# A change to a kernel

A Trainium2 kernel in Tile. Each change is traced through the code before it is run; then its result is given, and at the end why.

## The kernel

This version passes the check below.

~~~python
from contextlib import ExitStack
import concourse.bass as bass
import concourse.tile as tile
from concourse import mybir
from concourse.masks import make_identity
from concourse._compat import with_exitstack
F32 = mybir.dt.float32
BF16 = mybir.dt.bfloat16
I32 = mybir.dt.int32
U32 = mybir.dt.uint32
AF = mybir.ActivationFunctionType
ALU = mybir.AluOpType
AX = mybir.AxisListType
PSUM = bass.MemoryType.PSUM
DRAM = bass.MemoryType.DRAM
P = 128
TOP_K = 4
T = 128
LOG_T = 7
@with_exitstack
def adaln_ffn_kernel(
    ctx: ExitStack,
    tc: tile.TileContext,
    x: bass.AP,
    fside: bass.AP,
    cond: bass.AP,
    cond_wT: bass.AP,
    fc_bias: bass.AP,
    w_router: bass.AP,
    b_router: bass.AP,
    w1T: bass.AP,
    b1: bass.AP,
    w2T: bass.AP,
    b2: bass.AP,
    out: bass.AP,
):
    nc = tc.nc
    B, S, D = x.shape
    R = fside.shape[3]
    E = w_router.shape[1]
    H = w1T.shape[1]
    NC = S // P
    ND = D // P
    PB = S * TOP_K // T
    KEPT = 2
    WW = ND * P + 4 + D
    Q = 4
    CE = NC * E
    N = B * S
    NSLOT = E * N
    AHEAD = 22
    NT = B * PB + E - 1
    NTC = -(-(NT - AHEAD) // P)
    assert H == E * P and S == NC * P and D == ND * P and T == 1 << LOG_T and ND == NC == 4
    assert B % Q == 0 and B > 2 * Q and AHEAD <= min(P, Q * PB - (E - 1))
    x_v = x.rearrange("b (p c) d -> b p c d", c=NC)
    out_v = out.rearrange("b (p c) d -> b p c d", c=NC)
    const = ctx.enter_context(tc.tile_pool(name="const", bufs=1))
    dram = ctx.enter_context(tc.tile_pool(name="dram", bufs=1, space=DRAM))
    ps_t = ctx.enter_context(tc.tile_pool(name="ps_t", bufs=2, space=PSUM))
    ps_w = ctx.enter_context(tc.tile_pool(name="ps_w", bufs=2, space=PSUM))
    ps_m = ctx.enter_context(tc.tile_pool(name="ps_m", bufs=2, space=PSUM))
    ps_s = ctx.enter_context(tc.tile_pool(name="ps_s", bufs=2, space=PSUM))
    g_d = dram.tile([NSLOT, D], I32, name="g_d")
    y_d = dram.tile([NSLOT, D], I32, name="y_d")
    SYNC = mybir.DependencyInfo(mybir.DependencyClass.Sync, mybir.DependencyReason.DATA)
    def alone(ins):
        tc.declare_no_dep(ins.ins, group="put_g", reason="disjoint rows of the lists")
        tc.declare_no_dep(ins.ins, group="get_g", reason="the tiles that run ahead are full")
        tc.add_to_no_dep_group("put_g", ins.ins)
    small = ctx.enter_context(tc.tile_pool(name="small", bufs=2))
    vp = ctx.enter_context(tc.tile_pool(name="vp", bufs=2))
    gtp = ctx.enter_context(tc.tile_pool(name="gtp", bufs=5))
    xp = ctx.enter_context(tc.tile_pool(name="xp", bufs=KEPT))
    to_put = ExitStack()
    one = to_put.enter_context(tc.tile_pool(name="one", bufs=1, side="right"))
    gp = to_put.enter_context(tc.tile_pool(name="gp", bufs=2, side="right"))
    st1 = ExitStack()
    up = st1.enter_context(tc.tile_pool(name="up", bufs=1))
    wp = st1.enter_context(tc.tile_pool(name="wp", bufs=2))
    xs, vs = {}, {}
    def load(b):
        vs[b] = vp.tile([P, ND, R], F32, tag="v", name=f"v_{b}")
        nc.sync.dma_start(out=vs[b], in_=fside[b, 0].rearrange("(k p) r -> p k r", p=P))
        xs[b] = xp.tile([P, NC, D], F32, tag="x", name=f"x_{b}")
        nc.sync.dma_start(out=xs[b], in_=x_v[b])
    load(0)
    wc = const.tile([P, ND, D], F32, name="wc")
    nc.scalar.dma_start(out=wc, in_=cond_wT.rearrange("(k p) o -> p k o", p=P))
    fc_n = const.tile([ND, P], F32, name="fc_n")
    nc.gpsimd.dma_start(out=fc_n, in_=fc_bias.rearrange("(k p) -> k p", p=P))
    cond_n = const.tile([B, D], F32, name="cond_n")
    nc.gpsimd.dma_start(out=cond_n, in_=cond)
    wr = const.tile([P, ND, E], F32, name="wr")
    nc.gpsimd.dma_start(out=wr, in_=w_router.rearrange("(k p) e -> p k e", p=P))
    br = const.tile([P, E], F32, name="br")
    nc.gpsimd.dma_start(out=br, in_=b_router.partition_broadcast(P))
    b1_n = const.tile([E, P], F32, name="b1_n")
    nc.gpsimd.dma_start(out=b1_n, in_=b1.rearrange("(e p) -> e p", p=P))
    b2_b = const.tile([P, D], F32, name="b2_b")
    nc.gpsimd.dma_start(out=b2_b, in_=b2.partition_broadcast(P))
    if B > 1:
        load(1)
    wall = const.tile([P, E, WW], F32, name="wall")
    nc.gpsimd.memset(wall[:, :, ND * P : ND * P + 4], 0.0)
    w1_v = w1T.rearrange("(k p) h -> p k h", p=P)
    w2_v = w2T.rearrange("(e p) d -> p e d", p=P)
    def load_w(e):
        nc.sync.dma_start(
            out=wall[:, e, 0 : ND * P].rearrange("p (k j) -> p k j", j=P), in_=w1_v[:, :, e * P : (e + 1) * P]
        )
        nc.sync.dma_start(out=wall[:, e, ND * P + 4 : WW], in_=w2_v[:, e, :])
    ident = const.tile([P, P], F32, name="ident")
    make_identity(nc, ident)
    col_i = const.tile([P, P], I32, name="col_i")
    nc.gpsimd.iota(col_i, pattern=[[1, P]], base=0, channel_multiplier=0)
    row_i = const.tile([P, NTC], I32, name="row_i")
    nc.gpsimd.iota(row_i, pattern=[[P, NTC]], base=0, channel_multiplier=1)
    rest_i = const.tile([P, NTC], I32, name="rest_i")
    nc.gpsimd.iota(
        rest_i, pattern=[[-T * P, NTC]], base=NSLOT + (B * PB - AHEAD - 1) * T, channel_multiplier=-T
    )
    off_i = const.tile([P, E], I32, name="off_i")
    nc.gpsimd.iota(off_i, pattern=[[N, E]], base=0, channel_multiplier=0)
    col = const.tile([P, P], F32, name="col")
    nc.vector.tensor_copy(col, col_i)
    row = const.tile([P, NTC], F32, name="row")
    nc.vector.tensor_copy(row, row_i)
    upper = const.tile([P, P], BF16, name="upper")
    nc.vector.tensor_scalar(upper, col, row[:, 0:1], None, ALU.is_gt)
    ones = const.tile([P, P], BF16, name="ones")
    nc.vector.memset(ones, 1.0)
    ZB = 4
    zero = const.tile([P, ZB * D], F32, name="zero")
    nc.gpsimd.memset(zero, 0.0)
    def clear(i):
        nc.sync.dma_start(out=g_d[NSLOT - i * T : NSLOT - (i - 1) * T, :], in_=zero[:, 0:D].bitcast(I32))
    off = const.tile([P, E], F32, name="off")
    nc.vector.tensor_copy(off, off_i)
    free = const.tile([P, E], F32, name="free")
    nc.vector.tensor_copy(free, off_i)
    cum = const.tile([P, 1 + B * CE], F32, name="cum")
    nc.vector.memset(cum[:, 0:1], 0.0)
    first_q = const.tile([P, B * CE], F32, name="first_q")
    full = const.tile([P, E], F32, name="full")
    left = const.tile([P, E], F32, name="left")
    begun_by = const.tile([P, E], F32, name="begun_by")
    nc.vector.memset(begun_by, 0.0)
    row_t = [const.tile([P, 1], I32, name="row_a"), const.tile([P, NTC], I32, name="row_b")]
    blk_t = [const.tile([P, 1], I32, name="blk_a"), const.tile([P, NTC], I32, name="blk_b")]
    pt = ps_t.tile([P, 512], F32, tag="t", name="pt_fc")
    nc.tensor.transpose(pt[:, :ND], fc_n, ident[:ND, :ND])
    fcT = const.tile([P, ND], F32, name="fcT")
    nc.vector.tensor_copy(fcT, pt[:, :ND])
    pt = ps_t.tile([P, 512], F32, tag="t", name="pt_cond")
    for k in range(ND):
        nc.tensor.transpose(pt[:, k * B : (k + 1) * B], cond_n[:, k * P : (k + 1) * P], ident[:B, :B])
    biasT = const.tile([P, ND, B], F32, name="biasT")
    nc.vector.tensor_tensor(
        biasT,
        pt[:, : ND * B].rearrange("p (k b) -> p k b", b=B),
        fcT.unsqueeze(2).to_broadcast([P, ND, B]),
        ALU.add,
    )
    pt = ps_t.tile([P, 512], F32, tag="t", name="pt_b1")
    nc.tensor.transpose(pt[:, :E], b1_n, ident[:E, :E])
    nc.vector.tensor_copy(wall[:, :, ND * P], pt[:, :E])
    wes, xTs, gTs, grs, ohs, pres = {}, {}, {}, {}, {}, {}
    slot = const.tile([P, B, NC, TOP_K], I32, name="slot")
    uTs, uss, pls, pus = {}, {}, {}, {}
    RG = P // ND
    v4 = const.tile([P, ND, ND, RG], F32, name="v4")
    nc.gpsimd.memset(v4, 0.0)
    def spread_v(b):
        nc.scalar.copy(v4[:, :, :, 0:R], vs[b].unsqueeze(2).to_broadcast([P, ND, ND, R]))
    def turn_v(b):
        pu = ps_s.tile([P, ND, P], F32, tag="s", name=f"pu_{b}")
        for k in range(ND):
            nc.tensor.transpose(pu[:, k, :], v4[:, k].rearrange("p i r -> p (i r)"), ident)
        pus[b] = pu
    def weights(b):
        wes[b] = wp.tile([P, ND, D], F32, tag="we", name=f"we_{b}")
        pws = []
        for k in range(ND):
            pool, tag = ((ps_t, "t"), (ps_w, "w"))[k // 2]
            pws.append(pool.tile([P, D], F32, tag=tag, name=f"pw_{b}_{k}"))
            at = slice(k * RG, k * RG + R)
            nc.tensor.matmul(pws[k], lhsT=uTs[b][at, k * P : (k + 1) * P], rhs=uss[b][at, :], start=True, stop=True)
        for k in range(ND):
            nc.vector.tensor_tensor(wes[b][:, k, :], pws[k], wc[:, k, :], ALU.add)
    def turn_x(b, k):
        pt = ps_t.tile([P, NC, P], F32, tag="t", name=f"ptx_{b}_{k}")
        for c in range(NC):
            nc.tensor.transpose(pt[:, c, :], xs[b][:, c, k * P : (k + 1) * P], ident)
        t = wp.tile([P, S], F32, tag=f"xT{k}", name=f"xT_{b}_{k}")
        nc.vector.tensor_copy(t, pt.rearrange("p c t -> p (c t)"))
        xTs[b, k] = t
    pms = {}
    def cond_half(b, h):
        o = h // 2
        if h % 2 == 0:
            pms[o] = ps_m.tile([P, S], F32, tag="m", name=f"pc_{b}_{o}")
        for k in range(h % 2 * ND // 2, (h % 2 + 1) * ND // 2):
            ins = nc.tensor.matmul(
                pms[o], lhsT=wes[b][:, k, o * P : (o + 1) * P], rhs=xTs[b, k], start=(k == 0), stop=(k == ND - 1)
            )
        if h % 2:
            gelu(b, o, pms[o])
        return ins
    def gelu(b, o, pm):
        gTs[b, o] = gp.tile([P, S], F32, tag=f"g{o}", name=f"gT_{b}_{o}")
        nc.scalar.activation(gTs[b, o], pm, AF.Gelu, bias=biasT[:, o, b : b + 1])
    CG = P // ND
    wr_g = const.tile([P, ND, CG], F32, name="wr_g")
    nc.gpsimd.memset(wr_g, 0.0)
    nc.vector.tensor_copy(wr_g[:, :, 0:E], wr)
    pick4 = const.tile([P, E], F32, name="pick4")
    nc.vector.tensor_reduce(pick4, ident.rearrange("p (k e) -> p e k", e=CG)[:, 0:E, :], AX.X, ALU.add)
    parts = {}
    def logits_in(b):
        pa = ps_s.tile([P, S], F32, tag="s", name=f"pa_{b}")
        for k in range(ND):
            nc.tensor.matmul(
                pa[k * CG : (k + 1) * CG, :], lhsT=wr_g[:, k, :], rhs=gTs[b, k], start=True, stop=True,
            )
        parts[b] = one.tile([P, S], F32, tag="parts", name=f"parts_{b}")
        nc.scalar.copy(parts[b], pa)
    def logits(b):
        pls[b] = ps_s.tile([P, NC, E], F32, tag="s", name=f"pl_{b}")
        for c in range(NC):
            nc.tensor.matmul(pls[b][:, c, :], lhsT=parts[b][:, c * P : (c + 1) * P], rhs=pick4, start=True, stop=True)
    prs, exs = {}, {}
    def route_in(b):
        pr = one.tile([P, NC, E], F32, tag="pr", name=f"pr_{b}")
        nc.vector.tensor_tensor(pr, pls[b], br.unsqueeze(1).to_broadcast([P, NC, E]), ALU.add)
        mx = small.tile([P, NC], F32, tag="mx", name=f"mx_{b}")
        nc.vector.tensor_reduce(mx, pr, AX.X, ALU.max)
        nc.vector.tensor_tensor(pr, pr, mx.unsqueeze(2).to_broadcast([P, NC, E]), ALU.subtract)
        exs[b] = small.tile([P, NC, E], F32, tag="ex", name=f"ex_{b}")
        nc.scalar.activation(exs[b], pr, AF.Exp)
    def route(b):
        route_a(b)
        route_b(b)
        route_c(b)
    tis = {}
    def route_a(b):
        ex = exs[b]
        sm = small.tile([P, NC], F32, tag="sm", name=f"sm_{b}")
        nc.vector.tensor_reduce(sm, ex, AX.X, ALU.add)
        rs = small.tile([P, NC], F32, tag="rs", name=f"rs_{b}")
        nc.vector.reciprocal(rs, sm)
        nc.vector.tensor_tensor(ex, ex, rs.unsqueeze(2).to_broadcast([P, NC, E]), ALU.mult)
        top = small.tile([P, NC, 8], F32, tag="top", name=f"top_{b}")
        ti = tis[b] = small.tile([P, NC, 8], U32, tag="ti", name=f"ti_{b}")
        for c in range(NC):
            nc.vector.max(top[:, c, :], ex[:, c, :])
            nc.vector.max_index(ti[:, c, :], top[:, c, :], ex[:, c, :])
    def route_b(b):
        ti = tis[b]
        tf = small.tile([P, NC, TOP_K], F32, tag="tf", name=f"tf_{b}")
        nc.vector.tensor_copy(tf, ti[:, :, 0:TOP_K])
        oh = one.tile([P, NC, TOP_K, E], F32, tag="oh", name=f"oh_{b}")
        nc.vector.tensor_tensor(
            oh,
            tf.unsqueeze(3).to_broadcast([P, NC, TOP_K, E]),
            col[:, None, None, 0:E].to_broadcast([P, NC, TOP_K, E]),
            ALU.is_equal,
        )
        ohs[b] = oh
    def route_c(b):
        oh = ohs[b]
        mask = small.tile([P, NC, E], BF16, tag="mask", name=f"mask_{b}")
        with nc.allow_low_precision("counts of up to 4"):
            nc.vector.tensor_reduce(mask, oh.rearrange("p c j e -> p c e j"), AX.X, ALU.add)
        acc = small.tile([P, NC + 1, E], BF16, tag="acc", name=f"acc_{b}")
        nc.vector.memset(acc[:, 0, :], 0.0)
        for c in range(NC):
            nc.vector.tensor_tensor(acc[:, c + 1, :], acc[:, c, :], mask[:, c, :], ALU.add)
        ohs[b] = (oh, mask, acc)
    def turn_g(b, c):
        grs[b, c] = gp.tile([P, D], F32, tag=f"gr{c}", name=f"gr_{b}_{c}")
        pt = ps_t.tile([P, ND, P], F32, tag="t", name=f"ptg_{b}_{c}")
        for k in range(ND):
            nc.tensor.transpose(pt[:, k, :], gTs[b, k][:, c * P : (c + 1) * P], ident)
        if c % 2:
            nc.vector.tensor_copy(grs[b, c], pt.rearrange("p k f -> p (k f)"))
        else:
            nc.scalar.copy(grs[b, c], pt.rearrange("p k f -> p (k f)"))
    def count(q, ahead=False):
        n, at = Q * NC, Q * q * CE
        base = off if ahead else left
        v = first_q[:, at : at + n * E]
        w = v.rearrange("p (k e) -> p k e", e=E)
        nc.vector.tensor_tensor(
            w, lens[q].rearrange("p b c e -> p (b c) e"), base.unsqueeze(1).to_broadcast([P, n, E]), ALU.subtract
        )
        if ahead:
            nc.vector.tensor_tensor(w, w, full.unsqueeze(1).to_broadcast([P, n, E]), ALU.min)
        num = one.tile([P, n * E], I32, tag="num", name=f"num_{q}_{ahead}")
        nc.vector.tensor_scalar(num, v, float(T - 1), 0.0, ALU.add, ALU.max)
        nc.vector.tensor_scalar(num, num, LOG_T, None, ALU.logical_shift_right)
        has = one.tile([P, (n + 1) * E], F32, tag="has", name=f"has_{q}_{ahead}")
        nc.vector.tensor_copy(has[:, 0:E], begun_by)
        nc.vector.tensor_copy(has[:, E:], num)
        if not ahead:
            nc.vector.tensor_copy(begun_by, has[:, n * E :])
        nc.vector.tensor_tensor(v, has[:, E:], has[:, 0 : n * E], ALU.subtract)
        nc.vector.tensor_tensor_scan(
            cum[:, 1 + at : 1 + at + n * E], v, v, cum[:, at : at + 1], ALU.add, ALU.bypass
        )
        nc.vector.tensor_tensor(v, has[:, 0 : n * E], cum[:, at : at + n * E], ALU.subtract)
        nc.vector.tensor_scalar(v, v, float(T), None, ALU.mult)
        nc.vector.tensor_tensor(w, w, base.unsqueeze(1).to_broadcast([P, n, E]), ALU.add)
    def fill():
        fl = small.tile([P, E], F32, tag="fl", name="fl")
        nc.vector.tensor_tensor(fl, lens[0][:, Q - 1, NC - 1, :], off, ALU.subtract)
        fl_i = small.tile([P, E], I32, tag="fl_i", name="fl_i")
        nc.vector.tensor_copy(fl_i, fl)
        nc.vector.tensor_scalar(fl_i, fl_i, LOG_T, None, ALU.logical_shift_right)
        nc.vector.tensor_scalar(full, fl_i, float(T), None, ALU.mult)
    def take():
        n = Q * CE
        m = one.tile([P, (Q * NC + 1) * E], F32, tag="has", name="taken")
        nc.vector.tensor_scalar(m[:, 0 : n + 1], cum[:, 0 : n + 1], float(AHEAD), None, ALU.min)
        d = one.tile([P, Q * CE], F32, tag="own", name="taken_each")[:, 0:n]
        nc.vector.tensor_tensor(d, m[:, 1 : n + 1], m[:, 0:n], ALU.subtract)
        t = small.tile([P, E], F32, tag="fl", name="taken_list")
        nc.vector.tensor_reduce(t, d.rearrange("p (k e) -> p e k", e=E), AX.X, ALU.add)
        nc.vector.tensor_scalar(t, t, float(T), None, ALU.mult)
        nc.vector.tensor_tensor(left, off, t, ALU.add)
    pps, lens = {}, {}
    def rank(b):
        _, mask, acc = ohs[b]
        pp = pps[b] = ps_s.tile([P, 2 * NC + 1, E], F32, tag="s", name=f"pp_{b}")
        nc.tensor.matmul(
            pp[:, 0 : NC + 1, :].rearrange("p c e -> p (c e)"), lhsT=ones, rhs=acc.rearrange("p c e -> p (c e)"),
            start=True, stop=True,
        )
        inner = pp[:, NC + 1 :, :].rearrange("p c e -> p (c e)")
        nc.tensor.matmul(inner, lhsT=upper, rhs=mask.rearrange("p c e -> p (c e)"), start=True, stop=False)
        nc.tensor.matmul(
            inner, lhsT=ones, rhs=acc[:, 0:NC, :].rearrange("p c e -> p (c e)"), start=False, stop=True
        )
    def place(b):
        oh, pp = ohs[b][0], pps[b]
        at = free.unsqueeze(1).to_broadcast([P, NC, E])
        pos = one.tile([P, NC, E], F32, tag="pos", name=f"pos_{b}")
        nc.vector.tensor_tensor(pos, pp[:, NC + 1 :, :], at, ALU.add)
        q, i = divmod(b, Q)
        if i == 0:
            lens[q] = small.tile([P, Q, NC, E], F32, tag="len", name=f"len_{q}")
        nc.vector.tensor_tensor(lens[q][:, i], pp[:, 1 : NC + 1, :], at, ALU.add)
        nc.vector.tensor_copy(free, lens[q][:, i, NC - 1, :])
        nc.vector.tensor_tensor(oh, oh, pos.unsqueeze(2).to_broadcast([P, NC, TOP_K, E]), ALU.mult)
        sf = small.tile([P, NC, TOP_K], F32, tag="sf", name=f"sf_{b}")
        nc.vector.tensor_reduce(sf, oh, AX.X, ALU.add)
        nc.vector.tensor_copy(slot[:, b], sf)
    early = []
    def put(b, c, j, after):
        ins = nc.gpsimd.indirect_dma_start(
            out=g_d[:, :],
            out_offset=bass.IndirectOffsetOnAxis(ap=slot[:, b, c, j : j + 1], axis=0),
            in_=grs[b, c].bitcast(I32),
            in_offset=None,
        )
        tc.add_manual_dep(ins.ins, after.ins.name, SYNC, reason="spread over the products")
        alone(ins)
        if b < Q:
            early.append(ins.ins)
    ZL = P // E
    NZ = T // ZB // ZL
    pick_l = const.tile([P, E], F32, name="pick_l")
    nc.vector.tensor_reduce(pick_l, ident.rearrange("p (k e) -> p e k", e=E), AX.X, ALU.add)
    part_i = const.tile([P, NZ], I32, name="part_i")
    nc.gpsimd.iota(part_i, pattern=[[P, NZ]], base=0, channel_multiplier=1)
    nc.vector.tensor_scalar(part_i, part_i, E.bit_length() - 1, None, ALU.logical_shift_right)
    part = const.tile([P, NZ], F32, name="part")
    nc.vector.tensor_copy(part, part_i)
    zero_i = const.tile([P, 1 + NZ], I32, name="zero_i")
    def ends():
        both = one.tile([P, 2, E], F32, tag="both", name="both")
        nc.vector.tensor_scalar(both[:, 1, :], begun_by, float(T), None, ALU.mult)
        nc.vector.tensor_tensor(both[:, 1, :], both[:, 1, :], left, ALU.add)
        nc.vector.tensor_copy(both[:, 0, :], free)
        nc.vector.tensor_tensor(both, both, pick_l.unsqueeze(1).to_broadcast([P, 2, E]), ALU.mult)
        end = one.tile([P, 2], F32, tag="end", name="end")
        nc.vector.tensor_reduce(end, both, AX.X, ALU.add)
        up_i = small.tile([P, 1], I32, tag="up_i", name="up_i")
        nc.vector.tensor_scalar(up_i, end[:, 0:1], float(ZB - 1), None, ALU.add)
        nc.vector.tensor_scalar(up_i, up_i, ZB.bit_length() - 1, None, ALU.logical_shift_right)
        lim = small.tile([P, 2], F32, tag="lim", name="lim")
        nc.vector.tensor_scalar(lim[:, 0:1], up_i, float(ZB), None, ALU.mult)
        nc.vector.tensor_scalar(lim[:, 1:2], end[:, 1:2], 1.0 / ZB, None, ALU.mult)
        at = one.tile([P, 1 + NZ], F32, tag="at", name="at")
        nc.vector.tensor_scalar(at[:, 0:1], part[:, 0:1], end[:, 0:1], None, ALU.add)
        first_b = small.tile([P, 1], F32, tag="first_b", name="first_b")
        nc.vector.tensor_copy(first_b, up_i)
        nc.vector.tensor_scalar(at[:, 1:], part, first_b, None, ALU.add)
        skip = one.tile([P, 1 + NZ], F32, tag="skip", name="skip")
        nc.vector.tensor_scalar(skip[:, 0:1], at[:, 0:1], lim[:, 0:1], float(2 * NSLOT), ALU.is_ge, ALU.mult)
        nc.vector.tensor_scalar(skip[:, 1:], at[:, 1:], lim[:, 1:2], float(2 * NSLOT), ALU.is_ge, ALU.mult)
        nc.vector.tensor_tensor(at, at, skip, ALU.add)
        nc.vector.tensor_copy(zero_i, at)
    g_blocks = g_d.rearrange("(n r) d -> n (r d)", r=ZB)
    def put_zero(i, after):
        ins = nc.gpsimd.indirect_dma_start(
            out=g_blocks if i else g_d[:, :],
            out_offset=bass.IndirectOffsetOnAxis(ap=zero_i[:, i : i + 1], axis=0),
            in_=(zero if i else zero[:, 0:D]).bitcast(I32),
            in_offset=None,
            bounds_check=NSLOT // ZB - 1 if i else NSLOT - 1,
            oob_is_err=False,
        )
        tc.add_manual_dep(ins.ins, after.ins.name, SYNC, reason="spread over the products")
        alone(ins)
    tabs = {}
    def table_part(t, i, h, n):
        NP, m = (B if t else Q) * CE // n, NTC if t else 1
        if i == h == 0:
            tabs[t] = [small.tile([P, m, n], F32, tag=f"{k}{t}", name=f"{k}{t}") for k in ("rowf", "blk")]
        rowf, blk = tabs[t]
        at = h * NP
        le = one.tile([P, Q * CE], F32, tag="le", name=f"le_{t}_{i}_{h}")[:, 0:NP]
        own = one.tile([P, Q * CE], F32, tag="own", name=f"own_{t}_{i}_{h}")[:, 0:NP]
        nc.vector.tensor_scalar(le, cum[:, at : at + NP], row[:, i : i + 1], None, ALU.is_le)
        nc.vector.scalar_tensor_tensor(own, cum[:, at + 1 : at + 1 + NP], row[:, i : i + 1], le, ALU.is_gt, ALU.mult)
        nc.vector.tensor_tensor(
            le.rearrange("p (b e) -> p b e", e=E), own.rearrange("p (b e) -> p b e", e=E),
            col[:, None, 0:E].to_broadcast([P, NP // E, E]), ALU.mult,
        )
        nc.vector.tensor_reduce(blk[:, i, h : h + 1], le, AX.X, ALU.add)
        nc.vector.tensor_tensor(own, own, first_q[:, at : at + NP], ALU.mult)
        nc.vector.tensor_reduce(rowf[:, i, h : h + 1], own, AX.X, ALU.add)
    def table(t):
        n = NTC if t else 1
        row_s = small.tile([P, n], F32, tag=f"row_s{t}", name=f"row_s{t}")
        nc.vector.tensor_reduce(row_s, tabs[t][0], AX.X, ALU.add)
        blk_s = small.tile([P, n], F32, tag=f"blk_s{t}", name=f"blk_s{t}")
        nc.vector.tensor_reduce(blk_s, tabs[t][1], AX.X, ALU.add)
        step = small.tile([P, n], F32, tag=f"step{t}", name=f"step{t}")
        nc.vector.tensor_scalar(step, row[:, 0:n], float(T), None, ALU.mult)
        nc.vector.tensor_tensor(row_s, row_s, step, ALU.add)
        if t:
            last = small.tile([P, n], F32, tag="last", name="last")
            nc.vector.tensor_scalar(last, row[:, 0:n], cum[:, B * CE :], None, ALU.is_ge)
            rest = small.tile([P, n], F32, tag="rest", name="rest")
            nc.vector.tensor_copy(rest, rest_i)
            nc.vector.tensor_tensor(rest, rest, step, ALU.subtract)
            nc.vector.tensor_tensor(rest, rest, last, ALU.mult)
            nc.vector.tensor_tensor(row_s, row_s, rest, ALU.add)
            nc.vector.tensor_scalar(last, last, float(E - 1), None, ALU.mult)
            nc.vector.tensor_tensor(blk_s, blk_s, last, ALU.add)
        nc.vector.tensor_copy(row_t[t], row_s)
        nc.vector.tensor_scalar(blk_s, blk_s, float(WW), None, ALU.mult)
        nc.vector.tensor_copy(blk_t[t], blk_s)
    def table_ahead():
        table_part(0, 0, 0, 1)
        table(0)
    def turn_v_out(b):
        pu = pus[b].rearrange("r k p -> r (k p)")
        uTs[b] = up.tile([P, D], F32, tag="uT", name=f"uT_{b}")
        nc.vector.tensor_copy(uTs[b], pu)
        uss[b] = up.tile([P, D], F32, tag="us", name=f"us_{b}")
        nc.scalar.mul(uss[b], pu, 1.0 / (D * R))
    later = [(clear, i) for i in range(1, E)] + [(load_w, e) for e in range(E)]
    chores = {Q + 1: [(fill,), (count, 0, True)], Q + 2: [(take,), (table_ahead,)]}
    for q in range(B // Q - 1):
        chores.setdefault(Q * q + Q + (3 if q == 0 else 1), []).append((count, q))
    parts_of = [(table_part, 1, i, h, B // Q) for h in range(B // Q) for i in range(NTC)]
    known = NTC * (B // Q - 1)
    for k in range(known):
        chores.setdefault(B - 2 + k // 3, []).append(parts_of[k])
    def window(b):
        a = b - 1
        do = [[] for _ in range(2 * ND)]
        if b + 1 < B:
            do[0] += [(weights, b + 1)]
            do[2] += [(turn_x, b + 1, 0), (turn_x, b + 1, 1)]
            do[4] += [(turn_x, b + 1, 2), (turn_x, b + 1, 3)]
            if b > 0:
                do[1] += [(logits_in, a)]
                do[3] += [(logits, a), (route_in, a)]
                do[4] += [(route, a)]
                do[5] += [(turn_g, a, 0), (turn_g, a, 1)]
                do[6] += [(turn_g, a, 2), (turn_g, a, 3)]
                do[7] += [(rank, a), (place, a)]
            if b + 2 < B:
                do[2] += [(spread_v, b + 2)]
                do[5] += [(turn_v, b + 2), (turn_v_out, b + 2)]
        else:
            do[0] += [(logits_in, a)]
            do[1] += [(logits, a), (route_in, a)]
            do[2] += [(turn_g, a, 0), (turn_g, a, 1), (route, a)]
            do[3] += [(turn_g, a, 2), (turn_g, a, 3)]
            do[5] += [(rank, a), (place, a)]
        for h, what in zip((1, 3, 6), chores.get(b, ())):
            do[h] += [what]
        for h in range(2 * ND):
            ins = cond_half(b, h)
            for what, *args in do[h]:
                what(*args)
            if b > 1:
                for j in (0, 1):
                    put(b - 2, h // 2, h % 2 * 2 + j, ins)
            if later:
                what, *args = later.pop(0)
                what(*args)
    wall_f = wall.rearrange("p e w -> p (e w)")
    WHY = "worked out from the lists' lengths, which add up to TOP_K slots for each token"
    rows, gts, wcs, gss, hTs, mark, stores = {}, {}, {}, {}, {}, {}, []
    def tile_of(i):
        t = i >= AHEAD
        i -= AHEAD * t
        return t, (slice(i % P, i % P + 1), slice(i // P, i // P + 1))
    def fetch(i):
        t, at = tile_of(i)
        rows[i] = nc.values_load(
            row_t[t][at], engines=[mybir.EngineType.SP], min_val=0, max_val=NSLOT - T,
            skip_runtime_bounds_check_because=WHY,
        )
        gts[i] = gtp.tile([P, D], F32, tag="gt", name=f"gt_{i}")
        ins = nc.sync.dma_start(out=gts[i].bitcast(I32), in_=g_d[bass.DynSlice(rows[i], T), :])
        if not t:
            tc.declare_no_dep(ins.ins, group="put_g", keep=early, reason="a full tile has no slot of later elements")
            tc.add_to_no_dep_group("get_g", ins.ins)
    def pick(i):
        t, at = tile_of(i)
        w = nc.values_load(
            blk_t[t][at], engines=[mybir.EngineType.DVE], min_val=0, max_val=(E - 1) * WW,
            skip_runtime_bounds_check_because=WHY,
        )
        wcs[i] = wcp.tile([P, WW], F32, tag="wcur", name=f"wcur_{i}")
        nc.vector.tensor_copy(wcs[i], wall_f[:, bass.DynSlice(w, WW)])
    def turn(i):
        gs = gsp.tile([P, ND, T], F32, tag="gs", name=f"gs_{i}")
        pt = ps_t.tile([P, ND, T], F32, tag="t", name=f"pts_{i}")
        for k in range(ND):
            nc.tensor.transpose(pt[:, k, :], gts[i][:, k * P : (k + 1) * P], ident)
        nc.scalar.copy(gs.rearrange("p k t -> p (k t)"), pt.rearrange("p k t -> p (k t)"))
        gss[i] = gs
    def first(i):
        ph = ps_s.tile([P, T], F32, tag="s", name=f"ph_{i}")
        for k in range(ND):
            mark[0] = nc.tensor.matmul(
                ph, lhsT=wcs[i][:, k * P : (k + 1) * P], rhs=gss[i][:, k, :], start=(k == 0), stop=(k == ND - 1)
            )
        h = hp.tile([P, T], F32, tag="h", name=f"h_{i}")
        nc.scalar.activation(h, ph, AF.Relu, bias=wcs[i][:, ND * P : ND * P + 1])
        hTs[i] = h
    def second(i):
        y = yp.tile([P, D], F32, tag="y", name=f"y_{i}")
        py = ps_m.tile([P, D], F32, tag="m", name=f"py_{i}")
        nc.tensor.matmul(py, lhsT=hTs[i], rhs=wcs[i][:, ND * P + 4 : WW], start=True, stop=True)
        nc.scalar.copy(y, py)
        ins = nc.sync.dma_start(out=y_d[bass.DynSlice(rows[i], T), :], in_=y.bitcast(I32))
        tc.declare_no_dep(ins.ins, group="put_y", reason="tiles have slots of their own")
        tc.declare_no_dep(ins.ins, group="get_y", reason="the slots that were read belong to earlier tiles")
        tc.add_to_no_dep_group("put_y", ins.ins)
        stores.append(ins.ins)
    xrs, ygs = {}, {}
    def begun(b, c):
        n = b * NC + c + 1
        return max(AHEAD + E, n * PB // NC + E - 1)
    def load_x(b, c):
        if b >= B - KEPT:
            xrs[b, c] = xs[b][:, c, :]
            return
        k = (b * NC + c) % (XA + XB)
        pool, tag = (xap, "xa") if k < XA else (xbp, "xb")
        xrs[b, c] = pool.tile([P, D], F32, tag=tag, name=f"xr_{b}_{c}")
        nc.scalar.dma_start(out=xrs[b, c], in_=x_v[b][:, c, :])
    def get_y(b, c, j):
        if j % 2 == 0:
            ygs[b, c, j // 2] = ygp.tile([P, 2, D], F32, tag="yg", name=f"yg_{b}_{c}_{j}")
        ins = nc.gpsimd.indirect_dma_start(
            out=ygs[b, c, j // 2][:, j % 2, :].bitcast(I32),
            out_offset=None,
            in_=y_d[:, :],
            in_offset=bass.IndirectOffsetOnAxis(ap=slot[:, b, c, j : j + 1], axis=0),
        )
        new = stores[begun(b, c - 1) if b + c > 0 else 0 : begun(b, c)]
        tc.declare_no_dep(ins.ins, group="put_y", keep=new, reason="later tiles have no slot of this chunk")
        for p in new:
            tc.add_manual_dep(ins.ins, p.name, SYNC, reason="its rows")
        tc.keep_in_program_order(ins)
        tc.add_to_no_dep_group("get_y", ins.ins)
    def sum_b(b, c):
        nc.vector.tensor_tensor(xrs[b, c], xrs[b, c], b2_b, ALU.add)
    def sum_y(b, c, h):
        yg = ygs[b, c, h]
        nc.vector.tensor_tensor(yg[:, 0, :], yg[:, 0, :], yg[:, 1, :], ALU.add)
    def sum_x(b, c, h):
        nc.vector.tensor_tensor(xrs[b, c], xrs[b, c], ygs[b, c, h][:, 0, :], ALU.add)
    def store(b, c):
        nc.sync.dma_start(out=out_v[b][:, c, :], in_=xrs[b, c])
    work = {}
    GAP = 3
    XA, XB = 3, 8
    FREE = AHEAD - 4
    LAND = 3
    def plan(step, *what):
        work.setdefault(step, []).append(what)
    for b in range(B):
        for c in range(NC):
            at = max(begun(b, c) + GAP, at + TOP_K if b + c else 0)
            k = b * NC + c
            soon = FREE - 2 * XA + 2 * k if k < XA else FREE + 4 + k - XA
            plan(soon if k < XA + XB else max(at - 24, soon), load_x, b, c)
            for j in range(TOP_K):
                plan(at + j, get_y, b, c, j)
            plan(at + LAND, sum_b, b, c)
            for h in range(2):
                plan(at + LAND + 1 + 2 * h, sum_y, b, c, h)
                plan(at + LAND + 2 + 2 * h, sum_x, b, c, h)
            plan(at + LAND + 4, store, b, c)
    z = B - 1
    for step, *what in (
        (-1, logits_in, z), (0, logits, z), (0, route_in, z), (1, turn_g, z, 0), (1, turn_g, z, 1), (1, route_a, z),
        (2, route_b, z), (2, turn_g, z, 2), (3, route_c, z), (3, turn_g, z, 3), (4, rank, z), (5, place, z),
        (6, count, B // Q - 1), (7, ends), *((8 + k, *w) for k, w in enumerate(parts_of[known:])), (8 + NTC, table, 1),
    ):
        plan(step, *what)
    for i in range(NC * TOP_K):
        for k, b in enumerate((z - 1, z)):
            plan(8 * k + i // 2, lambda b, c, j: put(b, c, j, mark[0]), b, i // TOP_K, i % TOP_K)
    for i in range(1 + NZ):
        plan(16 + i // 3, lambda i: put_zero(i, mark[0]), i)
    ENG = mybir.EngineType
    with tc.manual_schedule(engines={ENG.PE, ENG.DVE, ENG.Activation}):
        spread_v(0)
        turn_v(0)
        turn_v_out(0)
        spread_v(1)
        for k in range(ND):
            turn_x(0, k)
            if k == 1:
                weights(0)
        turn_v(1)
        turn_v_out(1)
        for b in range(B):
            if 2 <= b + 2 < B:
                load(b + 2)
            window(b)
        st1.close()
        st2 = ExitStack()
        gsp = st2.enter_context(tc.tile_pool(name="gsp", bufs=2))
        wcp = st2.enter_context(tc.tile_pool(name="wcp", bufs=3))
        hp = st2.enter_context(tc.tile_pool(name="hp", bufs=2))
        yp = st2.enter_context(tc.tile_pool(name="yp", bufs=5))
        xap = st2.enter_context(tc.tile_pool(name="xap", bufs=XA))
        pick(0)
        for i in range(-4, max(work) + 1):
            if i == FREE:
                to_put.close()
                xbp = st2.enter_context(tc.tile_pool(name="xbp", bufs=XB, side="right"))
                ygp = st2.enter_context(tc.tile_pool(name="ygp", bufs=6, side="right"))
            if i + 4 < NT:
                fetch(i + 4)
            if 0 <= i + 1 < NT:
                turn(i + 1)
            if 0 <= i < NT:
                first(i)
            if 1 <= i <= NT:
                second(i - 1)
            if 1 <= i + 2 < NT:
                pick(i + 2)
            for what, *args in work.get(i, ()):
                what(*args)
        st2.close()
_OUTS = [((16, 512, 512), "float32")]
def kernel(
    x,
    fside_Bx1x1024x16_0,
    cond_1024,
    L0_cond_W,
    L0_cond_fc_bias,
    L0_ffn_w_router,
    L0_ffn_b_router,
    L0_ffn_w1,
    L0_ffn_b1,
    L0_ffn_w2,
    L0_ffn_b2,
):
    import numpy as _np
    import concourse.bacc as _bacc
    import concourse.tile as _tile
    from concourse import mybir as _mybir
    from concourse.bass_utils import run_bass_kernel_spmd as _run
    ins = {
        "x": x,
        "fside": fside_Bx1x1024x16_0,
        "cond": cond_1024,
        "cond_wT": _np.asarray(L0_cond_W).T,
        "fc_bias": L0_cond_fc_bias,
        "w_router": L0_ffn_w_router,
        "b_router": L0_ffn_b_router,
        "w1T": _np.asarray(L0_ffn_w1).T,
        "b1": L0_ffn_b1,
        "w2T": _np.asarray(L0_ffn_w2).T,
        "b2": L0_ffn_b2,
    }
    nc = _bacc.Bacc("TRN2", target_bir_lowering=False, num_devices=1)
    arrays, args = {}, []
    for name, value in ins.items():
        a = _np.ascontiguousarray(value)
        arrays[f"in_{name}_dram"] = a
        args.append(nc.dram_tensor(f"in_{name}_dram", a.shape, _mybir.dt.from_np(a.dtype), kind="ExternalInput").ap())
    for i, (shape, dtype) in enumerate(_OUTS):
        dt = _mybir.dt.from_np(_np.dtype(dtype))
        args.append(nc.dram_tensor(f"out_{i}_dram", shape, dt, kind="ExternalOutput").ap())
    with _tile.TileContext(nc) as tc:
        adaln_ffn_kernel(tc, *args)
    r = _run(nc, [arrays], core_ids=[0])
    return r.results[0]["out_0_dram"]
~~~

## The check

Each version is built for the chip and then run in the instruction-level simulator with its race detector on. The run must end, and the outputs must be finite and agree with the reference within bounds. A version can fail by a data race, a semaphore race, a deadlock, NaN or inf, wrong values, a read of memory that it has not written, or a refusal by the build. The simulator fills memory that was never written with NaN and refuses most reads of bytes that still belong to an earlier tile. Tile gives a tile its slot at its first write; tiles of one tag take their slots in the order in which the code first writes them, while other ready work may be reordered; a deadlock over slots is found when the kernel is built. The race detector takes semaphore waits and drains, with what follows from them, as order. Queue order serves between TensorE's matmuls and transposes, except in the row-tile case below; on another engine it does not order a compute instruction's write after an earlier compute instruction's read, whatever the distance. It also counts as data races, when nothing orders them, two engines on one PSUM bank and 32-partition quadrant, reads included; two matmuls from different row tiles of one tiling mode into one bank and quadrant; and two Pool instructions in which different Q7 cores both read or both write the same 16 partitions, the cores being counted from each operand's start partition. A wait on an engine's compute instruction covers its earlier compute instructions. Most reads of SBUF or PSUM bytes last written under another tensor's name are refused, padding included.

## Change 1, to the kernel above

~~~diff
--- before.py
+++ after.py
@@ -469,7 +469,7 @@
     parts_of = [(table_part, 1, i, h, B // Q) for h in range(B // Q) for i in range(NTC)]
     known = NTC * (B // Q - 1)
     for k in range(known):
-        chores.setdefault(B - 2 + k // 3, []).append(parts_of[k])
+        chores.setdefault(B - 2 + k // 4, []).append(parts_of[k])
     def window(b):
         a = b - 1
         do = [[] for _ in range(2 * ND)]
@@ -493,7 +493,7 @@
             do[2] += [(turn_g, a, 0), (turn_g, a, 1), (route, a)]
             do[3] += [(turn_g, a, 2), (turn_g, a, 3)]
             do[5] += [(rank, a), (place, a)]
-        for h, what in zip((1, 3, 6), chores.get(b, ())):
+        for h, what in zip((1, 3, 6, 7), chores.get(b, ())):
             do[h] += [what]
         for h in range(2 * ND):
             ins = cond_half(b, h)
@@ -502,6 +502,9 @@
             if b > 1:
                 for j in (0, 1):
                     put(b - 2, h // 2, h % 2 * 2 + j, ins)
+                if b == B - 1 and h >= 6:
+                    for j in (0, 1):
+                        put(a, 0, h % 2 * 2 + j, ins)
             if later:
                 what, *args = later.pop(0)
                 what(*args)
@@ -582,6 +585,7 @@
         tc.declare_no_dep(ins.ins, group="put_y", keep=new, reason="later tiles have no slot of this chunk")
         for p in new:
             tc.add_manual_dep(ins.ins, p.name, SYNC, reason="its rows")
+        tc.add_manual_dep(ins.ins, mark[0].ins.name, SYNC, reason="spread over the products")
         tc.keep_in_program_order(ins)
         tc.add_to_no_dep_group("get_y", ins.ins)
     def sum_b(b, c):
@@ -602,12 +606,12 @@
         work.setdefault(step, []).append(what)
     for b in range(B):
         for c in range(NC):
-            at = max(begun(b, c) + GAP, at + TOP_K if b + c else 0)
+            at = max(begun(b, c) + GAP, at + 3 if b + c else 0)
             k = b * NC + c
             soon = FREE - 2 * XA + 2 * k if k < XA else FREE + 4 + k - XA
             plan(soon if k < XA + XB else max(at - 24, soon), load_x, b, c)
             for j in range(TOP_K):
-                plan(at + j, get_y, b, c, j)
+                plan(at + 3 * j // TOP_K, get_y, b, c, j)
             plan(at + LAND, sum_b, b, c)
             for h in range(2):
                 plan(at + LAND + 1 + 2 * h, sum_y, b, c, h)
@@ -615,16 +619,18 @@
             plan(at + LAND + 4, store, b, c)
     z = B - 1
     for step, *what in (
-        (-1, logits_in, z), (0, logits, z), (0, route_in, z), (1, turn_g, z, 0), (1, turn_g, z, 1), (1, route_a, z),
-        (2, route_b, z), (2, turn_g, z, 2), (3, route_c, z), (3, turn_g, z, 3), (4, rank, z), (5, place, z),
-        (6, count, B // Q - 1), (7, ends), *((8 + k, *w) for k, w in enumerate(parts_of[known:])), (8 + NTC, table, 1),
+        (-1, logits_in, z), (-1, logits, z), (-1, route_in, z), (0, route_a, z), (0, turn_g, z, 0),
+        (1, route_b, z), (1, turn_g, z, 1), (1, turn_g, z, 2), (2, route_c, z), (2, turn_g, z, 3),
+        (3, rank, z), (3, place, z), (5, count, B // Q - 1), (6, ends),
+        *((7 + k, *w) for k, w in enumerate(parts_of[known:])), (7 + NTC, table, 1),
     ):
         plan(step, *what)
     for i in range(NC * TOP_K):
-        for k, b in enumerate((z - 1, z)):
-            plan(8 * k + i // 2, lambda b, c, j: put(b, c, j, mark[0]), b, i // TOP_K, i % TOP_K)
+        if i >= TOP_K:
+            plan((i - TOP_K) // 3, lambda b, c, j: put(b, c, j, mark[0]), z - 1, i // TOP_K, i % TOP_K)
+        plan(4 + i // 2, lambda b, c, j: put(b, c, j, mark[0]), z, i // TOP_K, i % TOP_K)
     for i in range(1 + NZ):
-        plan(16 + i // 3, lambda i: put_zero(i, mark[0]), i)
+        plan(12 + i // 3, lambda i: put_zero(i, mark[0]), i)
     ENG = mybir.EngineType
     with tc.manual_schedule(engines={ENG.PE, ENG.DVE, ENG.Activation}):
         spread_v(0)
~~~

### Trace

1. The diff, in order.
 - `chores` spreads the six known `table_part` calls as `k // 4` instead of `k // 3`.
 - The chore positions become `(1, 3, 6, 7)`.
 - In the last window, halves 6 and 7 also issue `put(a, 0, ...)`, which reads `slot` and `grs[14, 0]` and writes `g_d`.
 - `get_y` gains a Sync dependency on `mark[0]`, a TensorE matmul.
 - The plan spaces chunks by at least 3 steps, with gets at `at + 3 * j // TOP_K`. This touches tags `yg`, `xa` and `xb`.
 - The tail of element z=15 moves one step or so earlier. This touches `ps_s`, `ps_t`, `one`, `small` and `gp`.
 - The puts of elements 14 and 15 and the `put_zero` calls are replanned. Shapes and pools do not change.

2. Constants: B=16, S=D=512, NC=4, PB=16, Q=4. E is not printed with the inputs, so E=8 is taken for the numbers: NT=263, NTC=2, NZ=2. A larger E only enlarges the counts, and `begun` and NT carry the same E-1 term.

3. Chores. `parts_of` runs h outer and i inner, and `known` = 2·3 = 6. Window 14 now gets k=0..3, which are (i,h) = (0,0),(1,0),(0,1),(1,1); window 15 gets (0,2),(1,2). Is any dropped by `zip`? Window 14 has four and the tuple has four positions, so none is dropped. Windows 5 to 13 hold at most two each. Does h=2 read `cum` too early? `count` for q=2 is a chore of window 13, and `place(11)` ran in window 12. `tabs[1]` is created at i=h=0, which comes first. The fourth part in window 14 lands in `do[7]` after `rank, place` of 13. It shares only `le` and `own`, each of one buffer, and DVE takes them in program order with earlier uses behind them.

4. New puts in window 15. `a` = 14. Half 6 gives j=0,1 and half 7 gives j=2,3, all on chunk 0. Are `slot[:, 14]` and `grs[14, 0]` written by then? In the `else` branch, `turn_g, a, 0` is in `do[2]` and `(rank, a), (place, a)` are in `do[5]`; both precede half 6. The put follows `cond_half(15, 6)` by SYNC. Coverage: the tail plans i=4..15 for element 14 and the window did 0..3, so each of the 16 index columns is used once.

5. Remaining puts. Element 14 uses steps `(i - 4) // 3` = 0..3. `mark[0]` is set by `first(0)`, which precedes the work of step 0. Element 15 uses `4 + i // 2` = 4..11. Its `place` is at step 3 and its last `turn_g` is at step 2. `gp` has two buffers: `grs[15, c]` takes the slot of `grs[13, c]`, whose puts depend on halves of window 15, so that wait points backwards.

6. Does any put fall after a fetch that needs it? `fetch(22)` is the first with `t` true and is issued at step 18. It is not given the no-dep declarations of the `if not t:` branch, so it depends on every earlier put and `put_zero`. The last of these is at step 12. Tiles below 22 read full tiles of early elements, and they keep `early` as dependencies. `to_put.close()` at step 18 follows every use of `one` and `gp`.

7. Tail order. Step -1: `logits_in`, `logits`, `route_in`; 0: `route_a`; 1: `route_b`; 2: `route_c`; 3: `rank`, `place`; 5: `count`; 6: `ends`; 7 and 8: `table_part` with h=3; 9: `table`. Each producer precedes its reader. `row_t[1]` is needed at step 18 and `blk_t[1]` at step 20. `zero_i` is written at 6 and read at 12. `count` reads `lens[3]`, finished at 3.

8. PSUM in the tail. `ps_s` has two buffers: `pa_15`, `pl_15`, then `ph_0` in `pa`'s slot and `ph_1` in `pl`'s. `pa` is released by the Activation copy in step -1 and `pl` by `route_in`, also in step -1. `pp_15` comes after `ph_3` at step 3; `ph_4` takes `ph_3`'s slot, and `ph_5` takes `pp_15`'s after `place`. Can the manual order of PE, DVE and Activation form a cycle here? Step -1 issues `turn(0)` on PE, then the `pa` matmuls, the copy, the `pl` matmuls, then DVE and Exp; each waits on something listed earlier. For `ps_t`, step 1 makes `turn(2)`, `turn_g` 1 and `turn_g` 2; each reuse waits on a copy already listed. Two live tiles of one pool occupy different banks, so no new sharing arises.

9. Chunk timing. `begun` = max(30, 4n+7) with n = k+1. `at` = 33, 36, 39 and so on (3n+30) to n=20 (90), then 4n+10; the last is 266. Gets go at offsets 0, 0, 1, 2 and sums at +3 to +7. Does a sum come before its get? `sum_y` h=0 at +4 follows the gets at +0; h=1 at +6 follows +1 and +2.

10. `yg` has 6 buffers and two tiles per chunk, so chunk k+3 reuses chunk k. Its first tile is written no earlier than at+9, and chunk k's last `sum_x` on that slot is at +5. The second tile is written at +10, against +7. All waits point back.

11. `xa`/`xb`: chunk k takes the slot of k-11. Chunk 11 loads at max(66-24, 30) = 42, and chunk 0 stores at 40. Chunk 12 loads at 45, and chunk 1 stores at 43. The general margin is 33-24 = 9 against 7. Later spacing of 4 gives more. Elements 14 and 15 use `xs`, held by KEPT=2.

12. `y_d` order. Chunk 0 takes `stores[0:30]` at step 33, when 33 stores exist. Chunk 20 and later issue three steps after `begun`, formerly more. Does correctness rest on the old lag? `for p in new` adds a Sync edge for each new store; older ones were waited for by earlier gets, held by `keep_in_program_order`. At n=64, `begun`=263 and all 263 stores exist at step 266. The bound holds for small n: if at most 22 taken tiles have begun, the others are at most one unfilled tile per list, so 30 suffices.

13. The new `mark[0]` edge: at step s it names the last matmul of `first(s)`, and past 262 it names `first(262)`. Could the wait close a loop? `first(s)` needs `fetch(s)`, `turn(s)` and `pick(s)`, all listed earlier; none waits on this get. DVE sums depending on the get come in later steps. The Trainium skill's DMA page says DMA engines themselves do not wait on semaphores; the issuing sequencer does, so this holds Pool only, whose work at that point is gets.

14. Weighing. The riskiest new access is a `get_y` with only three steps of slack behind the stores; `tc.add_manual_dep(ins.ins, p.name, SYNC, reason="its rows")` closes it. The next is the early put of element 14, closed by `place` in `do[5]`. The tightest slot reuse among `yg`, `xa` and `xb` has a margin of two steps. No fault was met, so the forecast is that the version passes.

Verdict before the run: it passes the check (chance of passing: 90 in 100).

### Result

The version passed the check. It also gave the right result on a Trainium2 chip.

## Why change 1 passed

A near version read memory that it had not written, or went out of bounds:

~~~text
RuntimeError: Attempt to read data for DRAM tensor g_d_72 accessed memory that's partially uninitialized
~~~

From that version to this one (the hunks that bear on the fault; 5 others are left out):

~~~diff
--- before.py
+++ after.py
@@ -616,12 +620,16 @@
     z = B - 1
     for step, *what in (
-        (-1, logits_in, z), (0, logits, z), (0, route_in, z), (1, turn_g, z, 0), (1, turn_g, z, 1), (1, route_a, z),
-        (2, route_b, z), (2, turn_g, z, 2), (3, route_c, z), (3, turn_g, z, 3), (4, rank, z), (5, place, z),
-        (6, count, B // Q - 1), (7, ends), *((8 + k, *w) for k, w in enumerate(parts_of[known:])), (8 + NTC, table, 1),
+        (-1, logits_in, z), (-1, logits, z), (-1, route_in, z), (0, route_a, z), (0, turn_g, z, 0),
+        (1, route_b, z), (1, turn_g, z, 1), (1, turn_g, z, 2), (2, route_c, z), (2, turn_g, z, 3),
+        (3, rank, z), (3, place, z), (5, count, B // Q - 1), (6, ends),
+        *((7 + k, *w) for k, w in enumerate(parts_of[known:])), (7 + NTC, table, 1),
     ):
         plan(step, *what)
     for i in range(NC * TOP_K):
-        for k, b in enumerate((z - 1, z)):
-            plan(8 * k + i // 2, lambda b, c, j: put(b, c, j, mark[0]), b, i // TOP_K, i % TOP_K)
+        if i >= TOP_K:
+            plan((i - TOP_K) // 3, lambda b, c, j: put(b, c, j, mark[0]), z - 1, i // TOP_K, i % TOP_K)
+        plan(4 + i // 2, lambda b, c, j: put(b, c, j, mark[0]), z, i // TOP_K, i % TOP_K)
+    for i in range(1 + NZ):
+        plan(12 + i // 3, lambda i: put_zero(i, mark[0]), i)
     ENG = mybir.EngineType
     with tc.manual_schedule(engines={ENG.PE, ENG.DVE, ENG.Activation}):
~~~

The place that could most easily have broken is the last, partly filled tile of each expert list. `fetch` always copies T = 128 rows with `g_d[bass.DynSlice(rows[i], T), :]`, but the `put` calls write only the rows that received a token. `clear` zeroes only the last E - 1 tiles of `g_d`. The rows from a list's end (`free`) to the end of its last tile are written by `put_zero` alone, at indices that `ends` computes into `zero_i`.

This version keeps that write: `plan(12 + i // 3, lambda i: put_zero(i, mark[0]), i)`. `ends` is at step 6, so `zero_i` precedes it, and the first `fetch` with `t` true, tile 22, is issued at step 18. That fetch gets none of the no-dep declarations under `if not t:`, so Tile orders it after the zero writes.

The near version has no loop that plans `put_zero`. Its message, "accessed memory that's partially uninitialized" on `g_d_72`, fits such a tile: some rows put, the rest never written. The reader is likely a late `fetch`; the message does not name it. The rule, that unwritten DRAM may as a rule not be read, comes from the message and the check. The kernel before the change had the loop at `16 + i // 3`, also before step 18.

The trace in hindsight. The forecast was right. Step 6 decided it: `fetch(22)` at step 18 depends on every `put` and `put_zero`, the last at step 12 if E = 8; step 7 adds that `zero_i` is written at 6 and read from 12 on. Numbers in steps 2, 6, 9, 11, 12 and 13 rest on E = 8, a guess, since E is not printed. The trace treated `put_zero` only as a matter of order; it never asked which rows `put` leaves unwritten, which is what the near run shows. Step 14 put the greatest risk in `get_y` instead. The pass settles, for the simulator and this chip run, the three-step lag of `get_y` behind `begun` and the new `mark[0]` edge.

To carry over. When a change replans scattered writes into a buffer that is later read in fixed-size tiles, check that the writes which fill the partial tiles' remaining rows are still planned, after their indices are computed and before the first tile that reads them.
